# A change to a kernel

A Trainium2 kernel in raw Bass. Each change is traced through the code before it is run; then its result is given, and at the end why.

## The inputs

From the reference program:

~~~python
kernel_name = 'mk_gnn_resnorm_d2_gnn_r8_b397a4'
~~~

The reference program's inputs, by name, type and shape:

~~~text
x: float32 [2500, 256]
src: int32 [80000]
dst: int32 [80000]
edge_attr_64: float32 [80000, 64]
edge_type_8: int32 [80000]
L0_gnn_basis: float32 [4, 256, 256]
L0_gnn_comp: float32 [8, 4]
L0_gnn_loop_weight: float32 [256, 256]
L0_gnn_bias_param: float32 [256]
L1_gnn_W1: float32 [320, 256]
L1_gnn_b1: float32 [256]
L1_gnn_W2: float32 [256, 256]
L1_gnn_b2: float32 [256]
L1_gnn_Wg: float32 [320, 256]
L1_gnn_bg: float32 [256]
L1_gnn_gamma: float32 [256]
L1_gnn_beta: float32 [256]
~~~

## The kernel

This version passes the check below. Parts that the changes do not touch are left out, as marked.

~~~python
from contextlib import ExitStack
import concourse.bass as bass
from concourse import mybir
F32 = mybir.dt.float32
F32R = mybir.dt.float32r
I32 = mybir.dt.int32
ALU = mybir.AluOpType
ACT = mybir.ActivationFunctionType
AX = mybir.AxisListType
P = 128
GROUP = 5
WIDE = 2
QUAD = 4
RING0 = 5
PERIOD = 25
NODES_PER = 4
DRAIN0 = 12
BEAT0 = 12
# ... lines 19 to 25 stand in the diff
    TILES = G * GROUP
    DE = edge_T.shape[0]
    NB, NR = basis.shape[0], comp.shape[0]
    C = D // P
    NT = N // NODE_TILE
    PAIRS = G // 2
    QUADS = G // QUAD
    PER = QUAD * GROUP // WIDE
    CHUNKS = -(-TILES // WIDE)
    NWIN = 2 * QUAD * -(-N // (2 * QUAD * WIN))
# ... lines 36 to 46 stand in the diff
            return ctx.enter_context(nc.sbuf_tensor(name, shape, dt))
        def sem(name):
            return ctx.enter_context(nc.semaphore(name))
        bank = [ctx.enter_context(nc.psum_tensor(f"bank{i}", [P, 512], F32)) for i in range(8)]
        ident = sb("ident", [P, P])
# ... lines 52 to 56 left out
        src_slot = sb("src_slot", [P, RING0, GROUP], I32)
# ... lines 58 to 72 left out
        we_hi = sb("we_hi", [P, 2 * D], F32R)
        we_lo = sb("we_lo", [P, 2 * D], F32R)
# ... lines 75 to 87 left out
        late = sb("late", [1, G])
# ... lines 89 to 91 left out
        with ctx0:
            def sb0(name, shape, dt=F32):
                return ctx0.enter_context(nc.sbuf_tensor(name, shape, dt))
            sumT0 = sb0("sumT0", [P, KB, NPAD])
            x_rows = sb0("x_rows", [P, RING0 * GROUP, D])
            hot = sb0("hot", [P, GROUP, WIN])
            type_hot = sb0("type_hot", [P, GROUP, NR])
            comp_prod = sb0("comp_prod", [P, GROUP, NB, NR])
            comp_e = sb0("comp_e", [P, GROUP, NB])
            x1_s = sb0("x1_s", [P, D])
            xb_s = sb0("xb_s", [P, D])
            with ExitStack() as ctx_i:
                iota_i = ctx_i.enter_context(nc.sbuf_tensor("iota_i", [P, NPAD], I32))
                dst_i = ctx_i.enter_context(nc.sbuf_tensor("dst_i", [P, TILES], I32))
                typ_i = ctx_i.enter_context(nc.sbuf_tensor("typ_i", [P, TILES], I32))
            whot = sb0("whot", [P, 3, GROUP, NB, WIN])
# ... lines 108 to 114 stand in the diff
        msg = sb("msg", [P, QUAD * GROUP, D])
        sum_rows = sb("sum_rows", [P, D])
        f_xb = sb("f_xb", [P, NT, D])
        f_sum = sb("f_sum", [P, C, NODE_TILE])
# ... lines 119 to 124 stand in the diff
        f_rstd = sb("f_rstd", [P, 2, 1])
        f_shift = sb("f_shift", [P, 2, 1])
        ident_set, iota_set, consts = sem("ident_set"), sem("iota_set"), sem("consts")
        edges_in, weights_in = sem("edges_in"), sem("weights_in")
        core_open, core_seeded = sem("core_open"), sem("core_seeded")
        pool_zeroed, floats_ready, iota_ready, rel_ready = (
            sem("pool_zeroed"), sem("floats_ready"), sem("iota_ready"), sem("rel_ready"))
        ext_ready, ext_turned, ext2_ready, span_ready, wide_ready, plan_wide, widest_ready, plan_ready = (
            sem("ext_ready"), sem("ext_turned"), sem("ext2_ready"), sem("span_ready"), sem("wide_ready"),
            sem("plan_wide"), sem("widest_ready"), sem("plan_ready"))
        sums_zero, comp_turned, split_w, w_hi = sem("sums_zero"), sem("comp_turned"), sem("split_w"), sem("w_hi")
        src0_in = [sem(f"src0_in{q}") for q in range(RING0)]
        x_in = [sem(f"x_in{q}") for q in range(RING0)]
        x_used = sem("x_used")
        type_hot_ready, comp_prod_ready, comp_e_ready = (
            sem("type_hot_ready"), sem("comp_prod_ready"), sem("comp_e_ready"))
        hot0_ready, whot_ready, sum0_ready, sum0_added, layer0_summed = (
            sem("hot0_ready"), sem("whot_ready"), sem("sum0_ready"), sem("sum0_added"), sem("layer0_summed"))
        late_ready, late_max_ready, late_flag_ready = sem("late_ready"), sem("late_max_ready"), sem("late_flag_ready")
        xT_in = sem("xT_in")
        staged, mixed, stats_ready, var_ready, std_ready, rstd_ready = (
            sem("staged"), sem("mixed"), sem("stats_ready"), sem("var_ready"), sem("std_ready"), sem("rstd_ready"))
        x1_ready, x1_turned, x1T_ready = sem("x1_ready"), sem("x1_turned"), sem("x1T_ready")
        table_mm, table_ready = sem("table_mm"), sem("table_ready")
        sum1_begun, table_out, xb_ready, xb_out = sem("sum1_begun"), sem("table_out"), sem("xb_ready"), sem("xb_out")
        src1_in = [sem(f"src1_in{q}") for q in range(QUAD)]
        edge_in = [sem(f"edge_in{q}") for q in range(2)]
        edge_hi, edge_split = sem("edge_hi"), sem("edge_split")
        row_in = [sem(f"row_in{q}") for q in range(QUAD * GROUP)]
        z_ready, pre_ready, gate_ready, turned = (
            sem("z_ready"), sem("pre_ready"), sem("gate_ready"), sem("turned"))
        hi_ready, lo_ready, core_ready, msg_ready = (
            sem("hi_ready"), sem("lo_ready"), sem("core_ready"), sem("msg_ready"))
        hot1_ready, sum1_ready, sum1_kept, sum1_turned, sum1_added, layer1_summed = (
            sem("hot1_ready"), sem("sum1_ready"), sem("sum1_kept"), sem("sum1_turned"), sem("sum1_added"),
            sem("layer1_summed"))
        xb_in = sem("xb_in")
        sum_staged, sum_turned, z_normed, gammas_in, r_ready = (
            sem(s) for s in ("sum_staged", "sum_turned", "z_normed", "gammas_in", "r_ready"))
# ... lines 164 to 169 stand in the diff
            return isinstance(v, int)
        def rounds(eng, ring, step):
            for q in range(ring):
                step(q, q, 0)
            with eng.Fori(1, G // ring) as i:
                for q in range(ring):
                    step(q, ring * i + q, i)
            for q in range(G % ring):
                step(q, G - G % ring + q, G // ring)
        def slot0(q):
            return (0, 1, 0, 1, 2)[q % RING0]
        def periods(eng, step):
            for u in range(PERIOD):
                step(u, 0)
            with eng.Fori(1, G // PERIOD) as i:
                for u in range(PERIOD):
                    step(u, i)
            for u in range(DRAIN0):
                step(u, G // PERIOD)
# ... lines 189 to 223 left out
        def beat_at(k, beat, when):
# ... lines 225 to 227 left out
            return beat if not static(beat) or 0 <= beat < QUADS - BEAT0 else None
        def chunk_at(k, i, lag):
            at = k - lag
            if static(i) and not 0 <= PER * i + at < CHUNKS:
                return None
            return PER * i + at, at % PER, i + at // PER
        def chunk_of(tile):
            return tile // WIDE
        def group_at(k, i, lag, tile):
            at = chunk_at(k, i, lag)
            for four in range(QUAD):
                if at and at[1] == chunk_of(four * GROUP + tile):
                    g = QUAD * at[2] + four
                    return None if static(g) and g >= G else (g, four, at[2])
            return None
        def quad_at(k, i, lag):
            if not (at := chunk_at(k, i, lag)):
                return None
            if at[1] == PER - 1:
                return at[2], QUAD
# ... lines 248 to 253 stand in the diff
            return ten * WIDE, slice(ten * WIDE, ten * WIDE + width_of(u))
        def edge_slots(ten):
            return ten * WIDE % (2 * GROUP)
        def msg_slots(u, ten):
            return slice(ten * WIDE, ten * WIDE + width_of(u))
        def row_count(ten, it):
            return 16 * (it + 1)
        def pre_turned(u, ten):
            return bank[ten % 2][:, :].rearrange("p (c e) -> p c e", c=C)[:, :, 0:width_of(u) * P]
        def by_edge(first, u, ten):
            return bank[first + ten % 2][:, 0:width_of(u) * D].rearrange("p (j d) -> p j d", d=D)
        def settle(eng):
            eng.sem_inc(passed, 1)
        def nodes(n):
            return bass.ds(n * NODE_TILE, NODE_TILE)
        block = ctx.enter_context(nc.Block())
        @block.sync
        def _(sp):
            sp.dma_start(dst_i[:, :], dst).then_inc(edges_in, 16)
            sp.dma_start(typ_i[:, :], etype).then_inc(edges_in, 16)
            sp.dma_start(comp_bc[:, :],
                         comp.rearrange("(o r) b -> o (r b)", o=1).to_broadcast([P, NR * NB])).then_inc(edges_in, 16)
            def load_src0(q, g, i):
# ... lines 277 to 309 stand in the diff
        def _(pool):
            pool.memset(ident[:, :], 0.0).then_inc(pool_zeroed, 1)
            pool.iota(iota_i[:, :], [[1, NPAD]], base=0, channel_multiplier=0).then_inc(iota_set, 1)
            pool.wait_ge(pool_zeroed, 1)
            pool.affine_select(out=ident[:, :], in_=ident[:, :], compare_op=ALU.not_equal, fill=1.0,
                               base=0, pattern=[[-1, P]], channel_multiplier=1).then_inc(ident_set, 1)
            def gather_x(q, g, i):
                pool.wait_ge(src0_in[q], 16 * (i + 1))
                if not (static(g) and g < RING0):
                    pool.wait_ge(x_used, g - (RING0 - 1))
                    settle(pool)
                for j in range(GROUP):
                    pool.indirect_dma_start(
                        out=x_rows[:, q * GROUP + j, :], out_offset=None, in_=x,
                        in_offset=bass.IndirectOffsetOnAxis(ap=src_slot[:, q, j:j + 1], axis=0)).then_inc(x_in[q], 16)
            rounds(pool, RING0, gather_x)
            pool.wait_ge(table_out, 16 * NT)
            def gather_rows(four, g, it):
                pool.wait_ge(src1_in[four], 16 * (it + 1))
                settle(pool)
                for j in range(GROUP):
                    at = four * GROUP + j
                    if at % WIDE == 0 and not (static(it) and it == 0):
                        pool.wait_ge(msg_ready, PER * it + at // WIDE - (PER - 1))
# ... lines 334 to 340 left out
        def _(act):
# ... lines 342 to 344 left out
            for k in range(2, KB):
                act.activation(sumT0[:, k, :], zero[:, 0:1].to_broadcast([P, NPAD]), ACT.Copy).then_inc(sums_zero, 1)
# ... lines 347 to 363 left out
            ]:
                act.dma_start(to, at).then_inc(weights_in, 16)
            for c in range(C):
                act.activation(sumT1[:, c, N:NPAD], zero[:, 0:1].to_broadcast([P, NPAD - N]), ACT.Copy).then_inc(sums_zero, 1)
            act.wait_ge(plan_ready, 2)
            widest = act.value_load(span_i[0:1, 0:1], min_val=0, max_val=N)
            T = NODE_TILE
            def begin(n):
                if not (static(n) and n == 0):
                    act.wait_ge(mixed, n)
                act.activation(stage[:, :, :], sumT0[:, :, nodes(n)], ACT.Copy).then_inc(staged, 1)
            def load_xT(n):
                act.dma_start(xT_s[:, :, :], xT[:, :, nodes(n)]).then_inc(xT_in, 16)
            def dense(n):
# ... lines 378 to 385 left out
                act.activation(x1T[:, :, :].rearrange("p c n -> p (c n)"), bank[1][:, 0:C * T],
                               ACT.Copy).then_inc(x1T_ready, 1)
            def store_table(n):
                act.wait_ge(xb_ready, n + 1)
                act.dma_start(xb_dram[nodes(n), :], xb_s[0:T, :]).then_inc(xb_out, 16)
# ... lines 391 to 393 left out
                act.activation(sumT1[:, :, nodes(n)], x1T[:, :, :], ACT.Copy).then_inc(sum1_begun, 1)
            load_xT(0)
            with act.If(widest < WIN):
                def tile(n, i, m):
                    dense(n)
                    if not (static(n) and n == NT - 1):
                        i, m = (i, m + 1) if m < NODES_PER - 1 else (i + 1, 0)
                        before = groups_before(n + 1, i, m)
                        act.wait_ge(sum0_added, min(before, G) if static(before) else before)
# ... lines 403 to 408 left out
                with act.Fori(1, NT // NODES_PER - 1) as i:
                    for m in range(NODES_PER):
                        tile(NODES_PER * i + m, i, m)
                for m in range(NODES_PER):
                    tile(NT - NODES_PER + m, NT // NODES_PER - 1, m)
            with act.Else():
# ... lines 415 to 418 left out
                with act.Fori(1, NT - 1) as n:
                    begin(n)
                    dense(n)
                    store_table(n)
                begin(NT - 1)
                dense(NT - 1)
# ... lines 425 to 434 stand in the diff
                if not (static(beat) and beat == 0):
                    act.wait_ge(sum_turned, beat)
                act.activation(f_sum[:, :, :], sumT1[:, :, nodes(beat)], ACT.Copy).then_inc(sum_staged, 1)
            def deviation(beat):
# ... lines 439 to 445 left out
            def norms(beat):
# ... lines 447 to 452 left out
                if not (static(beat) and beat == NT):
# ... lines 454 to 460 left out
            def layer1(windows):
                def keep(s, wide):
# ... lines 463 to 465 left out
                    act.activation(sum_rows[0:wide, :], bank[6][0:wide, 0:D], ACT.Copy).then_inc(sum1_kept, 1)
                def tick(k, i, beat):
                    if at := chunk_at(k, i, 0):
                        u, ten, _ = at
# ... lines 470 to 477 left out
                    if at := chunk_at(k, i, 0):
                        u, ten, _ = at
                        act.wait_ge(pre_ready, u + 1)
                        gates = rows[:, row_slots(u, ten)[1], D:2 * D]
                        act.activation(gates, gates, ACT.Sigmoid).then_inc(gate_ready, 1)
# ... lines 483 to 486 left out
                        act.activation(by_edge(4, u, ten), b2_bc[:, :].rearrange("p (o d) -> p o d", o=1).to_broadcast(
                            [P, width_of(u), D]), ACT.Copy).then_inc(core_seeded, 1)
# ... lines 489 to 498 left out
                    if windows == 1:
                        if (m := beat_at(k, beat, 9)) is not None:
                            act.wait_ge(sum1_added, QUAD * i)
# ... lines 502 to 528 left out
        def _(pe):
            pe.wait_ge(ident_set, 1)
            pe.wait_ge(ext_ready, 2)
            for s in range(2):
                pe.transpose(bank[s][0:G, 0:P], ext[:, s, 0:G], ident[:, :]).then_inc(ext_turned, 1)
            pe.wait_ge(wide_ready, 2)
            for s in range(2):
                pe.matmul(bank[2 + s][:, 0:G], ext_wide[0:G, s, :], ident[0:G, 0:G]).then_inc(plan_wide, 1)
            pe.wait_ge(plan_ready, 2)
            widest = pe.value_load(span_i[0:1, 0:1], min_val=0, max_val=N)
            T = NODE_TILE
            def mix_x(n):
# ... lines 541 to 549 left out
                for c in range(C):
                    pe.matmul(bank[0][0:T, 0:D], xT_s[:, c, :], loop_sb[:, c, :], start=False, stop=False)
            def mix_sums(n, half):
                if half == 0:
                    pe.wait_ge(staged, n + 1)
                for k in range(half * KB // 2, (half + 1) * KB // 2):
                    last = pe.matmul(bank[0][0:T, 0:D], stage[:, k, :], basis_sb[:, k, :], start=False,
                                     stop=(k == KB - 1))
                if half == 1:
                    last.then_inc(mixed, 1)
            def turn_x1(n):
# ... lines 561 to 563 left out
                for c in range(C):
                    last = pe.transpose(bank[1][:, c * T:(c + 1) * T], x1_s[0:T, c * P:(c + 1) * P], ident[0:T, 0:T])
                last.then_inc(x1_turned, 1)
            def table(n):
                pe.wait_ge(x1T_ready, n + 1)
                if not (static(n) and n == 0):
                    pe.wait_ge(table_ready, n)
# ... lines 571 to 576 stand in the diff
                    if not first:
                        pe.wait_ge(sum0_added, s - 1)
                    for c in range(C):
                        for j in range(GROUP):
                            last = pe.matmul(bank[5 + slot][:, c * NB * WIN:(c + 1) * NB * WIN],
# ... lines 582 to 584 left out
                    last.then_inc(sum0_ready, 1)
                def group(q, g, i):
                    pe.wait_ge(x_in[q], 16 * GROUP * (i + 1))
                    if windows == 1:
                        step(q, slot0(q), g, static(g) and g < 2)
                        return
                    first = static(g) and g == 0
                    settle(pe)
                    if first:
                        for w in range(2):
                            step(q, w, w, True)
                    with pe.Fori(1 if first else 0, windows // 2 - 1) as w:
                        for v in range(2):
                            step(q, v, g * windows + 2 * w + v, False)
# ... lines 599 to 604 stand in the diff
                                      (2, lambda n: mix_sums(n, 1)), (4, turn_x1), (5, table)):
                        if (n := node0_at(u, i, lag)) is not None:
                            work(n)
                def whole(n):
                    mix_x(n)
                    mix_sums(n, 0)
# ... lines 611 to 620 stand in the diff
            with pe.If(widest < WIN):
                layer0(1)
            with pe.Else():
                layer0(NWIN)
            pe.wait_ge(split_w, 4)
            def turn_sums(beat):
# ... lines 627 to 629 left out
                settle(pe)
                for c in range(C):
                    last = pe.transpose(bank[7][0:T, D + c * P:D + (c + 1) * P], f_sum[:, c, :], ident[:, :])
                last.then_inc(sum_turned, 1)
            def layer1(windows):
                def sums(s, groups, first_msg, hots):
# ... lines 636 to 638 left out
                    for j in range(GROUP):
                        for four in range(groups):
                            last = pe.matmul(bank[6][four * WIN:(four + 1) * WIN, 0:D], hot1[:, four, j, :],
                                             msg[:, first_msg(four) + j, :], start=(j == 0), stop=(j == GROUP - 1))
                    last.then_inc(sum1_ready, 1)
                def turn(s, wide):
                    pe.wait_ge(sum1_kept, s + 1)
                    if not (static(s) and s == 0):
                        pe.wait_ge(sum1_added, QUAD * s)
                    settle(pe)
                    for c in range(C):
                        last = pe.transpose(bank[7][:, c * P:c * P + wide], sum_rows[0:wide, c * P:(c + 1) * P],
                                            ident[0:wide, 0:wide])
                    last.then_inc(sum1_turned, 1)
                def edge_products(k, i, lag):
                    u, ten, _ = chunk_at(k, i, lag)
                    width = width_of(u)
                    if at := group_at(k, i, lag, 0):
                        pe.wait_ge(edge_split, 2 * (at[0] + 1))
                    if not (static(u) and u < 2):
                        pe.wait_ge(lo_ready, u - 1)
                        pe.wait_ge(pre_ready, u - 1)
                    at = edge_slots(ten)
                    pair = edge_r[:, :, :].rearrange("p q e -> p (q e)")
# ... lines 663 to 671 stand in the diff
                        last = pe.matmul(to, lhs, we_lo[:, D:2 * D], start=False, stop=True)
                    last.then_inc(z_ready, 1)
                def turn_rows(u, ten, it):
                    at, _ = row_slots(u, ten)
                    width = width_of(u)
                    for j in range(width):
                        pe.wait_ge(row_in[at + j], row_count(ten, it))
                        for c in range(C):
                            to = (c * 2 + j) * P
                            last = pe.matmul(bank[ten % 2][:, to:to + P], rows[:, at + j, c * P:(c + 1) * P],
                                             ident[:, :], is_transpose=True, start=False,
                                             stop=(j == width - 1 and c == C - 1), skip_group_check=True)
                    last.then_inc(turned, 1)
                def second_product(u, ten):
                    pe.wait_ge(lo_ready, u + 1)
                    pe.wait_ge(core_seeded, u + 1)
                    for j in range(width_of(u)):
                        to = bank[4 + ten % 2][:, j * D:(j + 1) * D]
                        for c in range(C):
                            hi = h_hi[:, ten % 2, c, j * P:(j + 1) * P]
# ... lines 692 to 694 left out
                            last = pe.matmul(to, lo, w2_hi[:, c, :], start=False, stop=(c == C - 1),
                                             skip_group_check=True)
                    last.then_inc(core_ready, 1)
                def tick(k, i, beat):
# ... lines 699 to 704 left out
                    if windows == 1 and (at := quad_at(k, i, 2)):
                        s, groups = at
                        pe.wait_ge(msg_ready, PER * s + chunk_of(groups * GROUP - 1) + 1)
                        sums(s, groups, lambda four: GROUP * four, QUAD * s + groups)
                    if windows > 1 and (at := group_at(k, i, 2, GROUP - 1)):
                        g, own, it = at
                        pe.wait_ge(msg_ready, PER * it + chunk_of(own * GROUP + GROUP - 1) + 1)
# ... lines 712 to 730 left out
                for b in range(2):
                    pe.matmul(bank[4 + b][:, :], we_hi[:, 0:P], we_hi[:, :]).then_inc(core_open, 1)
# ... lines 733 to 745 left out
        def _(dve):
# ... lines 747 to 752 left out
            dve.tensor_copy(dst_f[:, :], dst_i[:, :]).then_inc(floats_ready, 1)
            dve.tensor_copy(typ_f[:, :], typ_i[:, :]).then_inc(floats_ready, 1)
            dve.tensor_copy(comp_T[:, :, :], comp_bc[:, :].rearrange("p (r b) -> p b r", r=NR)).then_inc(comp_turned, 1)
            dve.wait_ge(floats_ready, 2)
            by_group = dst_f[:, :].rearrange("p (g j) -> p g j", j=GROUP)
            dve.tensor_reduce(ext[:, 0, 0:G], by_group, AX.X, ALU.min).then_inc(ext_ready, 1)
            dve.tensor_reduce(ext[:, 1, 0:G], by_group, AX.X, ALU.max).then_inc(ext_ready, 1)
            dve.wait_ge(ext_turned, 2)
            dve.tensor_reduce(ext2[0:G, 0:1], bank[0][0:G, 0:P], AX.X, ALU.min).then_inc(ext2_ready, 1)
            dve.tensor_reduce(ext2[0:G, 1:2], bank[1][0:G, 0:P], AX.X, ALU.max).then_inc(ext2_ready, 1)
            dve.wait_ge(ext2_ready, 2)
            dve.tensor_tensor(ext2[0:G, 2:3], ext2[0:G, 1:2], ext2[0:G, 0:1], ALU.subtract).then_inc(span_ready, 1)
            dve.wait_ge(span_ready, 1)
            dve.tensor_copy(ext_wide[0:G, 0, :], ext2[0:G, 0:1].to_broadcast([G, P])).then_inc(wide_ready, 1)
            dve.tensor_copy(ext_wide[0:G, 1, :], ext2[0:G, 2:3].to_broadcast([G, P])).then_inc(wide_ready, 1)
            dve.wait_ge(plan_wide, 2)
            dve.tensor_copy(base_row[0:1, 0:G], bank[2][0:1, 0:G]).then_inc(plan_ready, 1)
            dve.tensor_tensor(dst_rel[:, :].rearrange("p (g j) -> p g j", j=GROUP), by_group,
                              bank[2][:, 0:G].rearrange("p (g o) -> p g o", o=1).to_broadcast([P, G, GROUP]),
                              ALU.subtract).then_inc(rel_ready, 1)
            dve.tensor_reduce(span_f[0:1, 0:1], bank[3][0:1, 0:G], AX.X, ALU.max).then_inc(widest_ready, 1)
            dve.wait_ge(iota_set, 1)
            dve.tensor_copy(iota[:, :], iota_i[:, :]).then_inc(iota_ready, 1)
            dve.wait_ge(iota_ready, 1)
            for i in range(G // PERIOD):
                first = i * NODES_PER * NODE_TILE
                rounds_of = PERIOD // RING0
                dve.tensor_tensor(
# ... lines 781 to 784 left out
                    ALU.subtract).then_inc(late_ready, 1)
            dve.wait_ge(late_ready, G // PERIOD)
# ... lines 787 to 801 left out
            def make_hot(to, g, window, ready):
                shape = [P, GROUP, WIN]
# ... lines 804 to 809 left out
            def layer0(windows):
                def comp_of_edges(g):
# ... lines 812 to 817 left out
                    shape = [P, GROUP, NB, NR]
# ... lines 819 to 824 left out
                    dve.tensor_reduce(comp_e[:, :, :], comp_prod[:, :, :, :], AX.X, ALU.add).then_inc(comp_e_ready, 1)
                    dve.wait_ge(comp_e_ready, g + 1)
                def weigh(slot, g, s, window, first):
# ... lines 828 to 831 left out
                    shape = [P, GROUP, NB, WIN]
                    dve.tensor_tensor(
                        whot[:, slot, :, :, :],
                        hot[:, :, :].rearrange("p j (o w) -> p j o w", o=1).to_broadcast(shape),
                        comp_e[:, :, :].rearrange("p j (b o) -> p j b o", o=1).to_broadcast(shape),
                        ALU.mult).then_inc(whot_ready, 1)
                def add(slot, s, base):
# ... lines 839 to 841 left out
                    to = sumT0[:, :, bass.ds(base, WIN)]
                    dve.tensor_tensor(to, to, bank[5 + slot][:, 0:KB * WIN].rearrange("p (k w) -> p k w", k=KB),
                                      ALU.add).then_inc(sum0_added, 1)
                def release_rows():
                    dve.sem_inc(x_used, 1)
                if windows == 1:
                    def time(u, i):
                        if at := group0_at(u, i):
# ... lines 850 to 861 stand in the diff
                        if u == 0 and static(i) and i == G // PERIOD:
                            dve.wait_ge(sum0_added, G)
                            dve.sem_inc(layer0_summed, 1)
                    periods(dve, time)
                else:
                    def group(q, g, i):
                        comp_of_edges(g)
                        settle(dve)
                        first = static(g) and g == 0
                        if first:
                            for w in range(2):
                                weigh(w, g, w, w, True)
                                add(w, w, w * WIN)
                        with dve.Fori(1 if first else 0, windows // 2) as w:
                            for v in range(2):
                                s = g * windows + 2 * w + v
# ... lines 878 to 883 stand in the diff
                        add_beta(n)
# ... lines 885 to 895 stand in the diff
                dve.tensor_copy(w2_hi[:, :, :], w2[:, :, :]).then_inc(w_hi, 1)
                dve.wait_ge(w_hi, 2)
                dve.tensor_tensor(we_lo[:, :], we[:, :], we_hi[:, :].bitcast(F32), ALU.subtract).then_inc(split_w, 2)
                dve.tensor_tensor(w2_lo[:, :, :], w2[:, :, :], w2_hi[:, :, :].bitcast(F32),
                                  ALU.subtract).then_inc(split_w, 2)
            T = NODE_TILE
            def variance0(n):
                dve.wait_ge(mixed, n + 1)
                dve.bn_stats(stats[0:T, :], bank[0][0:T, 0:D]).then_inc(stats_ready, 1)
                dve.wait_ge(stats_ready, n + 1)
                settle(dve)
                dve.bn_aggr(mv[0:T, :], stats[0:T, :]).then_inc(var_ready, 1)
            def norm0(n):
# ... lines 909 to 913 left out
                dve.tensor_scalar(x1_s[0:T, :], bank[0][0:T, 0:D], mv[0:T, 0:1], rstd[0:T, 0:1], ALU.subtract,
                                  ALU.mult).then_inc(x1_ready, 1)
            def add_beta(n):
                if not (static(n) and n == 0):
                    dve.wait_ge(xb_out, 16 * n)
                dve.wait_ge(x1_ready, n + 1)
                dve.tensor_tensor(xb_s[0:T, :], x1_s[0:T, :], beta_bc[0:T, :], ALU.add).then_inc(xb_ready, 1)
            def table(n):
# ... lines 922 to 924 left out
                dve.tensor_tensor(table_s[0:T, :], bank[2][0:T, :], bx_bc[0:T, :], ALU.add).then_inc(table_ready, 1)
            with dve.If(widest < WIN):
                layer0(1)
            with dve.Else():
                layer0(NWIN)
            dve.wait_ge(sums_zero, KB + C)
# ... lines 931 to 937 stand in the diff
                dve.wait_ge(fstats_ready[h], n + 1)
                settle(dve)
                dve.bn_aggr(f_mv[0:T, h, :], f_stats[0:T, h, :]).then_inc(fvar_ready[h], 1)
            def variance_of_sums(beat):
                dve.wait_ge(sum_turned, beat + 1)
                variance(0, beat, bank[7][0:T, D:2 * D])
# ... lines 944 to 954 left out
            def add_residual(beat):
                dve.wait_ge(gammas_in, beat + 1)
                dve.tensor_tensor(f_z[0:T, :], f_z[0:T, :],
                                  f_xb[0:T, bass.ds(beat, 1), :].rearrange("p o d -> p (o d)"),
                                  ALU.add).then_inc(r_ready, 1)
# ... lines 960 to 968 left out
            def layer1(windows):
# ... lines 970 to 973 left out
                dve.wait_ge(sum1_begun, NT)
# ... lines 975 to 978 left out
                def add(s, four, base, before):
# ... lines 980 to 983 left out
                    to = sumT1[:, :, bass.ds(base, WIN)]
                    turned_rows = bank[7][:, 0:C * P].rearrange("p (c w) -> p c w", c=C)
                    dve.tensor_tensor(to, to, turned_rows[:, :, four * WIN:(four + 1) * WIN],
                                      ALU.add).then_inc(sum1_added, 1)
                def tick(k, i, beat):
                    def weigh_messages(u, ten, it):
                        if ten == 0 and not (static(it) and it == 0):
                            dve.wait_ge(sum1_ready, it if windows == 1 else QUAD * STEPS * it)
                        dve.wait_ge(gate_ready, u + 1)
                        dve.wait_ge(core_ready, u + 1)
                        dve.tensor_tensor(msg[:, msg_slots(u, ten), :], rows[:, row_slots(u, ten)[1], D:2 * D],
                                          by_edge(4, u, ten), ALU.mult).then_inc(msg_ready, 1)
                    if at := chunk_at(k, i, 0):
                        u, ten, it = at
# ... lines 998 to 1006 stand in the diff
                        u, ten, it = at
                        dve.wait_ge(hi_ready, u + 1)
                        half, wide = ten % 2, width_of(u) * P
                        dve.scalar_tensor_tensor(out=h_lo[:, half, :, 0:wide], in0=pre_turned(u, ten), scalar=0.0,
                                                 in1=h_hi[:, half, :, 0:wide].bitcast(F32), op0=ALU.max,
                                                 op1=ALU.subtract).then_inc(lo_ready, 1)
# ... lines 1013 to 1015 left out
                    if windows == 1:
                        if at := group_at(k, i, 3, 0):
                            g, four, it = at
                            spread(four, g, it, None)
                        early, late_two = (5, 6) if static(i) and i == QUADS else (7, 9)
                        if at := quad_at(k, i, early):
                            bases[:] = bases_of(*at)
                            if (m := beat_at(k, beat, PER + k)) is not None:
                                dve.wait_ge(z_normed, m + 1)
                            for four in range(min(at[1], 2)):
                                add(at[0], four, bases[four], QUAD * at[0] + four)
# ... lines 1027 to 1055 left out
                dve.wait_ge(sum1_added, G * windows)
# ... lines 1057 to 1063 left out
                dve.wait_ge(xb_in, 16 * NT)
                if windows == 1:
                    add_residual(NT - 2)
                    variance_of_residual(NT - 2)
                    whole(NT - 1)
                else:
                    whole(0)
                    with dve.Fori(1, NT) as n:
                        whole(n)
                scale_and_shift(NT)
# ... lines 1074 to 1077 left out
def kernel(x, src, dst, edge_attr_64, edge_type_8, L0_gnn_basis, L0_gnn_comp, L0_gnn_loop_weight,
           L0_gnn_bias_param, L1_gnn_W1, L1_gnn_b1, L1_gnn_W2, L1_gnn_b2, L1_gnn_Wg, L1_gnn_bg,
           L1_gnn_gamma, L1_gnn_beta):
    import numpy as np
    import concourse.bacc as bacc
    from concourse.bass_utils import run_bass_kernel_spmd
    x = np.asarray(x)
    N, D = x.shape
    E = np.asarray(src).shape[0]
# ... lines 1087 to 1092 stand in the diff
        "src": laid(np.asarray(src).reshape(tiles // GROUP, GROUP, P).transpose(0, 2, 1)),
# ... lines 1094 to 1099 stand in the diff
        "beta": laid(L1_gnn_beta),
    }
    nc = bacc.Bacc("TRN2", target_bir_lowering=False, num_devices=1)
    args = {name: nc.dram_tensor(f"in_{name}", a.shape, mybir.dt.from_np(a.dtype), kind="ExternalInput").ap()
            for name, a in arrays.items()}
    out = nc.dram_tensor("out_rows", [N, D], F32, kind="ExternalOutput").ap()
    build(nc, **args, out=out)
    r = run_bass_kernel_spmd(nc, [{f"in_{name}": a for name, a in arrays.items()}], core_ids=[0])
    return r.results[0]["out_rows"]
~~~

## The check

Each version is built for the chip and then run in the instruction-level simulator with its race detector on. The run must end, and the outputs must be finite and agree with the reference within bounds. A version can fail by a data race, a semaphore race, a deadlock, NaN or inf, wrong values, a read of memory that it has not written, or a refusal by the build. The simulator fills memory that was never written with NaN and refuses most reads of bytes that still belong to an earlier tile.

## Change 1, to the kernel above

~~~diff
--- before.py
+++ after.py
@@ -19,7 +19,8 @@
 WIN = 32
 NODE_TILE = 125
 EPS = 1e-5
-def build(nc, x, xT, src, dst, etype, edge_T, basis, comp, loop_w, bias0,
+SPILLED = (2, 4, 7, 9)
+def build(nc, x, xT, src, dst, etype, edge_T, edge_spilled_T, basis, comp, loop_w, bias0,
           W1, b1, W2, b2, Wg, bg, gamma, beta, out):
     N, D = x.shape
     G = src.shape[0]
@@ -36,11 +37,14 @@
     STEPS = NWIN // QUAD
     NPAD = NWIN * WIN
     KB = C * NB
+    SPILLS = len(SPILLED) * QUADS
+    assert SPILLS == G - 1
     assert G % QUAD == 1 and NT * NODE_TILE == N and 2 * DE == P and KB == 8
     assert G == NT // NODES_PER * PERIOD and PERIOD == RING0 * (NODES_PER + 1)
     GE = GROUP * P
     h_table = nc.dram_tensor("node_table", [N, 2 * D], F32, kind="Internal").ap()
     xb_dram = nc.dram_tensor("x1_beta_rows", [N, D], F32, kind="Internal").ap()
+    z_dram = nc.dram_tensor("edge_gates", [SPILLS, P, WIDE * D], F32, kind="Internal").ap()
     ctx = ExitStack()
     with ctx:
         def sb(name, shape, dt=F32):
@@ -108,7 +112,10 @@
             stage = sb0("stage", [P, KB, NODE_TILE])
             table_s = sb0("table_s", [P, 2 * D])
             x1T = sb0("x1T", [P, C, NODE_TILE])
-        edge_f = sb("edge_f", [P, 2, GE])
+            e0_f = sb0("e0_f", [DE, WIDE * P])
+            e0_r = sb0("e0_r", [P, WIDE * P], F32R)
+            z0_s = sb0("z0_s", [P, WIDE * D])
+        edge_f = sb("edge_f", [DE, 2, GE])
         edge_r = sb("edge_r", [P, 2, GE], F32R)
         h_hi = sb("h_hi", [P, 2, C, 2 * P], F32R)
         h_lo = sb("h_lo", [P, 2, C, 2 * P], F32R)
@@ -119,6 +126,7 @@
         f_z = sb("f_z", [P, D])
         f_out = sb("f_out", [P, D])
         rows = sb("rows", [P, QUAD * GROUP, 2 * D])
+        z_s = sb("z_s", [P, len(SPILLED), WIDE * D])
         f_stats = sb("f_stats", [P, 2, 6])
         f_mv = sb("f_mv", [P, 2, 2])
         f_std = sb("f_std", [P, 2, 1])
@@ -164,6 +172,9 @@
         fstats_ready, fvar_ready = ([sem(f"{s}{h}") for h in range(2)] for s in ("fstats_ready", "fvar_ready"))
         fstd_ready, frstd_ready, fshift_ready, out_normed = (
             sem(s) for s in ("fstd_ready", "frstd_ready", "fshift_ready", "out_normed"))
+        e0_in, e0_hi, e0_split = sem("e0_in"), sem("e0_hi"), sem("e0_split")
+        z0_ready, z0_kept, z0_out = sem("z0_ready"), sem("z0_kept"), sem("z0_out")
+        z_in = [sem(f"z_in{j}") for j in range(len(SPILLED))]
         passed = sem("passed")
         out_done = sem("out_done")
         def static(v):
@@ -248,6 +259,10 @@
             if static(at[0]) and at[0] == CHUNKS - 1:
                 return at[2], G % QUAD
             return None
+        def spilled(u, ten):
+            return ten in SPILLED and not (static(u) and u >= PER * QUADS)
+        def spill_at(g, lag):
+            return None if static(g) and not 0 <= g - lag < SPILLS else g - lag
         def width_of(u):
             return TILES - WIDE * u if static(u) and u == CHUNKS - 1 else WIDE
         def row_slots(u, ten):
@@ -277,33 +292,65 @@
                 if not (static(g) and g < RING0):
                     sp.wait_ge(x_in[q], 16 * GROUP * i)
                 sp.dma_start(src_slot[:, q, :], src[g, :, :]).then_inc(src0_in[q], 16)
-            rounds(sp, RING0, load_src0)
+            def load_spilled(s):
+                if static(s) and s == 0:
+                    sp.wait_ge(floats_ready, 2)
+                    sp.wait_ge(iota_ready, 1)
+                else:
+                    sp.wait_ge(e0_split, s)
+                sp.dma_start(e0_f[:, :], edge_spilled_T[:, bass.ds(s * WIDE * P, WIDE * P)]).then_inc(e0_in, 16)
+            def store_gates(s):
+                sp.wait_ge(z0_kept, s + 1)
+                sp.dma_start(z_dram[bass.ds(s, 1), :, :].rearrange("o p d -> (o p) d"),
+                             z0_s[:, :]).then_inc(z0_out, 16)
+            def load0(q, g, i):
+                if not (static(g) and g >= G):
+                    load_src0(q, g, i)
+                if (s := spill_at(g, RING0 + 2)) is not None:
+                    store_gates(s)
+                if (s := spill_at(g, RING0)) is not None:
+                    load_spilled(s)
+            for g in range(2 * RING0):
+                load0(g % RING0, g, g // RING0)
+            with sp.Fori(2, G // RING0) as i:
+                for q in range(RING0):
+                    load0(q, RING0 * i + q, i)
+            for g in range(G, SPILLS + RING0 + 2):
+                load0(g % RING0, g, g // RING0)
             sp.wait_ge(layer0_summed, 1)
             sp.wait_ge(staged, NT)
             def load_edges(four, it):
                 g, q = QUAD * it + four, four % 2
                 if not (static(g) and g < 2):
                     sp.wait_ge(edge_split, 2 * (g - 1))
-                for half in range(2):
-                    sp.dma_start(edge_f[half * DE:(half + 1) * DE, q, :],
-                                 edge_T[:, bass.ds(g * GE, GE)]).then_inc(edge_in[q], 16)
+                sp.dma_start(edge_f[:, q, :], edge_T[:, bass.ds(g * GE, GE)]).then_inc(edge_in[q], 16)
                 if not (static(it) and it == 0):
                     for j in range(GROUP):
                         sp.wait_ge(row_in[four * GROUP + j], 16 * it)
                 sp.dma_start(src_slot[:, four, :], src[g, :, :]).then_inc(src1_in[four], 16)
+            def load_gates(j, it):
+                if not (static(it) and it == 0):
+                    sp.wait_ge(pre_ready, PER * it + SPILLED[j] + 1 - PER)
+                sp.dma_start(z_s[:, j, :], z_dram[bass.ds(len(SPILLED) * it + j, 1), :, :].rearrange(
+                    "o p d -> (o p) d")).then_inc(z_in[j], 16)
             def load_nodes(n):
                 sp.dma_start(f_xb[0:NODE_TILE, bass.ds(n, 1), :].rearrange("p o d -> p (o d)"),
                              xb_dram[nodes(n), :]).then_inc(xb_in, 16)
             for four in range(QUAD):
                 load_edges(four, 0)
-            sp.wait_ge(xb_out, 16 * NT)
+                if four == 0:
+                    sp.wait_ge(z0_out, 16 * SPILLS)
+                    sp.wait_ge(xb_out, 16 * NT)
+                load_gates(four, 0)
             with sp.Fori(1, NT + 1) as it:
                 for four in range(QUAD):
                     load_edges(four, it)
+                    load_gates(four, it)
                 load_nodes(it - 1)
             with sp.Fori(NT + 1, QUADS) as it:
                 for four in range(QUAD):
                     load_edges(four, it)
+                    load_gates(four, it)
             load_edges(0, QUADS)
             sp.wait_ge(out_done, 16 * NT)
         @block.gpsimd
@@ -425,10 +472,10 @@
                 store_table(NT - 1)
             def split_hi(four, it):
                 g, q = QUAD * it + four, four % 2
-                act.wait_ge(edge_in[q], 32 * (2 * it + four // 2 + 1))
+                act.wait_ge(edge_in[q], 16 * (2 * it + four // 2 + 1))
                 if not (static(g) and g < 2):
                     act.wait_ge(z_ready, PER * it + chunk_of((four - 1) * GROUP - 1) + 1)
-                act.activation(edge_r[:, q, :], edge_f[:, q, :], ACT.Copy).then_inc(edge_hi, 1)
+                act.activation(edge_r[0:DE, q, :], edge_f[:, q, :], ACT.Copy).then_inc(edge_hi, 1)
             split_hi(0, 0)
             split_hi(1, 0)
             def stage_sums(beat):
@@ -571,6 +618,18 @@
                 for c in range(C):
                     last = pe.matmul(bank[2][0:T, :], x1T[:, c, :], wx[:, c, :], start=(c == 0), stop=(c == C - 1))
                 last.then_inc(table_mm, 1)
+            def spilled_gates(s):
+                if static(s) and s == 0:
+                    pe.wait_ge(split_w, 4)
+                pe.wait_ge(e0_split, s + 1)
+                if not (static(s) and s == 0):
+                    pe.wait_ge(z0_kept, s)
+                for j in range(WIDE):
+                    lhs = e0_r[:, j * P:(j + 1) * P]
+                    to = bank[3][:, j * D:(j + 1) * D]
+                    pe.matmul(to, lhs, we_hi[:, D:2 * D], start=True, stop=False)
+                    last = pe.matmul(to, lhs, we_lo[:, D:2 * D], start=False, stop=True)
+                last.then_inc(z0_ready, 1)
             def layer0(windows):
                 def step(q, slot, s, first):
                     pe.wait_ge(whot_ready, s + 1)
@@ -599,6 +658,8 @@
                     step(q, 0, g * windows + windows - 2, False)
                     step(q, 1, g * windows + windows - 1, False)
                 def time(u, i):
+                    if (s := spill_at(PERIOD * i + u, 2)) is not None:
+                        spilled_gates(s)
                     if at := group0_at(u, i):
                         group(at[1], at[0], PERIOD // RING0 * i + u // RING0)
                     for lag, work in ((0, mix_x), (1, lambda n: mix_sums(n, 0)),
@@ -611,10 +672,15 @@
                     mix_sums(n, 1)
                     turn_x1(n)
                     table(n)
+                def alone(q, g, i):
+                    if (s := spill_at(g, 2)) is not None:
+                        spilled_gates(s)
+                    group(q, g, i)
                 if windows == 1:
                     periods(pe, time)
                 else:
-                    rounds(pe, RING0, group)
+                    rounds(pe, RING0, alone)
+                    spilled_gates(SPILLS - 1)
                     whole(0)
                     with pe.Fori(1, NT) as n:
                         whole(n)
@@ -663,9 +729,10 @@
                     edges = pair[:, at * P:(at + width) * P]
                     for c in range(C):
                         for part in (we_hi, we_lo):
-                            pe.matmul(bank[ten % 2][:, c * 2 * P:(c * 2 + width) * P], part[:, c * P:(c + 1) * P], edges,
-                                      start=(c == 0 and part is we_hi), stop=False, skip_group_check=True)
-                    for j in range(width):
+                            last = pe.matmul(bank[ten % 2][:, c * 2 * P:(c * 2 + width) * P],
+                                             part[:, c * P:(c + 1) * P], edges,
+                                             start=(c == 0 and part is we_hi), stop=False, skip_group_check=True)
+                    for j in range(0 if spilled(u, ten) else width):
                         lhs = pair[:, (at + j) * P:(at + j + 1) * P]
                         to = bank[2 + ten % 2][:, j * D:(j + 1) * D]
                         pe.matmul(to, lhs, we_hi[:, D:2 * D], start=True, stop=False)
@@ -850,12 +917,13 @@
                             g, q = at
                             comp_of_edges(g)
                             weigh(slot0(q), g, g, None, static(g) and g < 2)
+                        if u == 2 and static(i) and i == 0:
+                            split_weights()
                         if not static(i) or 0 < PERIOD * i + u <= G:
                             g = PERIOD * i + u
                             add(slot0(u - 1), g - 1, base_of(g - 1))
                             release_rows()
-                        if u == 8 and static(i) and i == 0:
-                            split_weights()
+                        spill(PERIOD * i + u)
                         for lag, work in ((3, variance0), (4, norm0), (5, add_beta), (6, table)):
                             if (n := node0_at(u, i, lag)) is not None:
                                 work(n)
@@ -878,6 +946,8 @@
                                 weigh(v, g, s, 2 * w + v, False)
                                 add(v, s, (2 * w + v) * WIN)
                         release_rows()
+                        settle(dve)
+                        spill(g)
                     def whole(n):
                         variance0(n)
                         norm0(n)
@@ -885,11 +955,24 @@
                         table(n)
                     split_weights()
                     rounds(dve, RING0, group)
+                    spill(G)
                     dve.wait_ge(sum0_added, G * windows)
                     dve.sem_inc(layer0_summed, 1)
                     whole(0)
                     with dve.Fori(1, NT) as n:
                         whole(n)
+            def spill(g):
+                if (s := spill_at(g, 2)) is not None:
+                    dve.wait_ge(z0_ready, s + 1)
+                    if not (static(s) and s == 0):
+                        dve.wait_ge(z0_out, 16 * s)
+                    dve.tensor_copy(z0_s[:, :], bank[3][:, :]).then_inc(z0_kept, 1)
+                if (s := spill_at(g, 1)) is not None:
+                    dve.wait_ge(e0_in, 16 * (s + 1))
+                    dve.tensor_copy(e0_r[0:DE, :], e0_f[:, :]).then_inc(e0_hi, 1)
+                    dve.wait_ge(e0_hi, s + 1)
+                    dve.tensor_tensor(e0_r[DE:P, :], e0_f[:, :], e0_r[0:DE, :].bitcast(F32),
+                                      ALU.subtract).then_inc(e0_split, 1)
             def split_weights():
                 dve.wait_ge(weights_in, 16 * 16)
                 dve.tensor_copy(we_hi[:, :], we[:, :]).then_inc(w_hi, 1)
@@ -931,7 +1014,7 @@
             def split_lo(g, q, half):
                 dve.wait_ge(edge_hi, g + 1)
                 at = slice(half * GE // 2, (half + 1) * GE // 2)
-                dve.tensor_tensor(edge_r[DE:P, q, at], edge_f[DE:P, q, at], edge_r[DE:P, q, at].bitcast(F32),
+                dve.tensor_tensor(edge_r[DE:P, q, at], edge_f[:, q, at], edge_r[0:DE, q, at].bitcast(F32),
                                   ALU.subtract).then_inc(edge_split, 1)
             def variance(h, n, of):
                 dve.bn_stats(f_stats[0:T, h, :], of).then_inc(fstats_ready[h], 1)
@@ -998,9 +1081,15 @@
                         at, slots = row_slots(u, ten)
                         for j in range(width_of(u)):
                             dve.wait_ge(row_in[at + j], row_count(ten, it))
-                        dve.wait_ge(z_ready, u + 1)
                         gates = rows[:, slots, D:2 * D]
-                        dve.tensor_tensor(gates, by_edge(2, u, ten), gates, ALU.add).then_inc(pre_ready, 1)
+                        if spilled(u, ten):
+                            j = SPILLED.index(ten)
+                            dve.wait_ge(z_in[j], 16 * (it + 1))
+                            z = z_s[:, j, :].rearrange("p (j d) -> p j d", d=D)
+                        else:
+                            dve.wait_ge(z_ready, u + 1)
+                            z = by_edge(2, u, ten)
+                        dve.tensor_tensor(gates, z, gates, ALU.add).then_inc(pre_ready, 1)
                     if at := chunk_at(k, i, 2):
                         weigh_messages(*at)
                     if at := chunk_at(k, i, 0):
@@ -1087,6 +1176,10 @@
     tiles = E // P
     def laid(a):
         return np.ascontiguousarray(np.asarray(a))
+    per = QUAD * GROUP // WIDE
+    bodies = tiles // (QUAD * GROUP)
+    in_steps = np.asarray(edge_attr_64)[:bodies * per * WIDE * P].reshape(bodies, per, WIDE * P, -1)
+    spilled_steps = in_steps[:, list(SPILLED)]
     arrays = {
         "x": laid(x),
         "xT": laid(x.T.reshape(D // P, P, N).transpose(1, 0, 2)),
@@ -1094,6 +1187,7 @@
         "dst": laid(np.asarray(dst).reshape(tiles, P).T),
         "etype": laid(np.asarray(edge_type_8).reshape(tiles, P).T),
         "edge_T": laid(np.asarray(edge_attr_64).T),
+        "edge_spilled_T": laid(spilled_steps.transpose(3, 0, 1, 2).reshape(spilled_steps.shape[3], -1)),
         "basis": laid(L0_gnn_basis), "comp": laid(L0_gnn_comp), "loop_w": laid(L0_gnn_loop_weight),
         "bias0": laid(L0_gnn_bias_param), "W1": laid(L1_gnn_W1), "b1": laid(L1_gnn_b1), "W2": laid(L1_gnn_W2),
         "b2": laid(L1_gnn_b2), "Wg": laid(L1_gnn_Wg), "bg": laid(L1_gnn_bg), "gamma": laid(L1_gnn_gamma),
~~~

### Trace

1. Hunks in order.
- `SPILLED`, a new argument `edge_spilled_T`, `SPILLS`, an assert, DRAM `z_dram`.
- `e0_f`, `e0_r`, `z0_s` added to the layer-0 scope. `edge_f` shrinks to DE partitions. `z_s` is added after `rows`.
- Semaphores `e0_in`, `e0_hi`, `e0_split`, `z0_ready`, `z0_kept`, `z0_out`, `z_in[4]`.
- Helpers `spilled`, `spill_at`.
- sync: `load_spilled`, `store_gates`, `load_gates`, one edge DMA instead of two.
- ACT: `edge_in` count 16, output `edge_r[0:DE]`.
- PE: `spilled_gates` into bank 3. Gate products are skipped in layer 1 for spilled chunks.
- DVE: `split_weights` moves to u==2, `spill` is added, `split_lo` reads partitions 0:DE, the gate add reads `z_s`.
- Host: `edge_spilled_T` is packed.

2. Sizes. The asserts and the G-column transposes fit D=256, C=2, NB=4, DE=64, with G=125, NT=20, N=2500, TILES=625, QUADS=31, PER=10, CHUNKS=313. `SPILLS` = 4*31 = 124 = G-1. NPAD=2560.

3. Do the new layer-0 buffers land on live bytes? `iota_i`, `dst_i`, `typ_i` take 10240+2500+2500 = 15240 B, released before `whot`. `whot` 7680, `stage` 4000, `table_s` 2048 and `x1T` 1000 end at 14728. `e0_f` is then about 14728..15752, over the tail of `typ_i`. `load_spilled(0)` waits `floats_ready` 2 and `iota_ready` 1, which follow the reads of `typ_i`, `dst_i` and `iota_i`. `e0_r` and `z0_s` lie above. The layer-0 scope grows by 4096 B. The exact total needs omitted declarations; the visible buffers suggest roughly 200 KiB against 208, so no overflow is shown.

4. Does `z_s` overwrite something live? With `edge_f`, `edge_r`, `h_hi`, `h_lo`, `msg`, `sum_rows`, `f_xb`, `f_sum`, `f_z`, `f_out`, `rows` before it, it starts near 104 KB and ends near 113 KB. Beneath are the tail of `x_rows`, `hot`, the comp buffers, `x1_s`, `xb_s` and part of `whot`. Sync has waited `layer0_summed`, `staged` NT, `z0_out` 16*SPILLS and `xb_out` 16*NT. The last closes `xb_s`. ACT issues the final store after `dense(NT-1)`, whose `x1T` copy needs the x1 transposes, so PE is done with `x1_s`. `layer0_summed` closes `hot`, `whot` and `x_rows`. The shifted `f_stats` and its neighbours fall in `whot`, also finished.

5. Sync counts in layer 0. `load0(5)` issues `load_spilled(0)`. `load0(7)` issues `store_gates(0)` and then `load_spilled(2)`. The dynamic loop covers g=10..124, with s at most 119 for loads and 117 for stores. The tail g=125..130 gives loads 120..123 and stores 118..123. Nothing is missed or out of range.

6. Is each buffer protected over one step? `e0_f`: the reload waits `e0_split` s, after both DVE reads. `e0_r`: at `spill(g)` DVE first waits `z0_ready` g-1, so PE has finished step g-2 before step g-1 is written. The subtraction waits `e0_hi` s+1. Bank 3: PE waits `z0_kept` s before rewriting. `z0_s`: DVE waits `z0_out` 16*s. Only one DMA is in flight on each of `e0_in` and `z0_out`, so 16-counts are unambiguous.

7. Can layer 0 stop? At time g PE needs `e0_split` g-1 and `z0_kept` g-2, both from `spill(g-1)`. DVE at time g needs `z0_ready` g-1 from the head of PE time g. For g=2, `split_w` 4 is raised before `spill(2)`, since `split_weights` was moved ahead; at the old u==8 it would be too late. A node's `mix_sums` waits `staged`, hence `sum0_added`. If PE sits in time t, DVE can still finish `spill(t)` and reach `add` at t+1, because `add` stands before `spill`. Sync at `load0(g)` needs only DVE time g-5, while DVE time g-4 needs what `load0(g)` supplies. Middle trip g=60: store 53 waits `z0_kept` 54, made at DVE time 55; load 55 waits `e0_split` 55, same time. No cycle appears, though some node timings are in omitted lines.

8. Last trips: `spill(124)` splits s=123 and keeps 122. PE at 125 does 123 and `spill(125)` keeps it. Times 126 and up yield None. In the wide branch `alone(124)` does 122, then `spilled_gates(123)` and `spill(G)` finish.

9. Bank 3 at its borders. Before: the planning reduce reads it, but PE's first write follows `e0_split` 1 on DVE. After: layer-1 chunk 1 writes bank 3 after `edge_split` 2, incremented by a DVE instruction far behind the last `z0_kept`. The Trainium skill's PSUM page calls VectorE's queue strict FIFO, which orders them. The two column halves each open with start=True, but the first group has already closed, and clearing bits leaves data.

10. `spilled_gates` operands: `e0_r` full 128 partitions, hi in 0:64, lo in 64:128, both written before `e0_split`. DVE's two SBUF inputs both start at partition 0; only the output starts at 64. The Trainium skill's VectorE page ties its hang to differing input quadrants, so that is clear. F32R outputs go through DVE or ACT as before.

11. Edge loads in layer 1: one DMA gives 16 per group. For g=4it+four ACT waits 16*(2it+four//2+1): g=0 gives 16, g=2 gives 32, g=4 gives 48. Correct. DVE writing `edge_r[DE:P]` without ACT's earlier write: it waits `edge_hi`, and ACT waited `z_ready` for group g-2, so PE's old reads are over.

12. `z_ready` on spilled chunks: `last` is now bound to the final pre-product, so each chunk still increments once, after its edge reads. Skipping the gate product leaves banks 2 and 3 unused in that chunk. The tail u=310..312 is static and unspilled for both PE and DVE, including ten=2, width 1.

13. `load_gates`: j=0, it=1 waits `pre_ready` 3, the read of chunk 2. it=30, j=3 waits 300, chunk 299. Could this starve edge loads? `load_edges(2, it)` follows `pre_ready` 10it-5, while `split_hi` of that group waits `z_ready` 10it+3, later. Group 4it+1 is loaded after 10it-7, ahead of its use. The first waits on `z0_out` and `xb_out` depend on no edge group. No deadlock.

14. Values: host packing orders columns as (body, spilled step, edge), so s=4it+j is chunk 10it+SPILLED[j]. Bank layout (j d) matches the `z_s` view. The DRAM readback waits all 124 stores.

15. Weighing: no fault follows. The riskiest new accesses are the `z_s` load over layer-0 bytes, closed by `sp.wait_ge(xb_out, 16 * NT)` with `layer0_summed`, and bank 3's reuse, closed by `pe.wait_ge(z0_kept, s)`. The remaining doubt is omitted timing lines and space. The forecast is a pass.

Verdict before the run: it passes the check (chance of passing: 82 in 100).

### Result

The version passed the check. It also gave the right result on a Trainium2 chip.

## Why change 1 passed

A near version failed with a data race:

~~~text
RaceCondition: Single-core race (core 0)
WRITE(z_s) without proper synchronization with prior op READ(xb_s) that updates xb_out to 320, but this WRITE only waited on xb_out >= 304. Both are SDMA packets (numbered per (queue, engine) ring, over the whole run, in the order their producers registered them): prior is packets on HWDGE queue of Activation (qActDynamicHW) engines 0,1,2,3,4 (#74 on engine 0); current is packets on HWDGE queue of SP (qSPDynamicHW) engines 0,1,2,3,4,5,6,7,8,9,10,11,12,13,14,15 (#384 on engine 0): different DMA queues, and nothing but a waited semaphore orders packets across queues. Remedy: wait the earlier DMA [cut]
[cut]
~~~

From that version to this one:

~~~diff
--- before.py
+++ after.py
@@ -337,9 +337,10 @@
                 sp.dma_start(f_xb[0:NODE_TILE, bass.ds(n, 1), :].rearrange("p o d -> p (o d)"),
                              xb_dram[nodes(n), :]).then_inc(xb_in, 16)
-            sp.wait_ge(z0_out, 16 * SPILLS)
             for four in range(QUAD):
                 load_edges(four, 0)
+                if four == 0:
+                    sp.wait_ge(z0_out, 16 * SPILLS)
+                    sp.wait_ge(xb_out, 16 * NT)
                 load_gates(four, 0)
-            sp.wait_ge(xb_out, 16 * NT)
             with sp.Fori(1, NT + 1) as it:
                 for four in range(QUAD):
~~~

The easiest place to break is the first `load_gates`. Counted per partition from the start of the layer-0 scope, `z_s` starts near byte 104424 and ends near 112616 by the visible sizes, so its later slots lie over layer-0 `x1_s`, `xb_s` and part of `whot`. `xb_s` is still the source of an ACT-queue store when layer 0 ends. Neither `layer0_summed`, `staged` nor `z0_out` counts that store. Only `sp.wait_ge(xb_out, 16 * NT)` does, and it now stands before the first `load_gates(four, 0)`.

The near version issued four gate loads first and waited `xb_out` after them. Its message says exactly this: WRITE(z_s) against READ(xb_s), which raises `xb_out` to 320 = 16*20, with only 304 = 16*19 waited. The 304 is likely inherited from `dve.wait_ge(xb_out, 16 * n)` in `add_beta` at n=19. The two DMAs run on the Activation and SP queues. The message states the deciding rule, that nothing but a waited semaphore orders packets across queues. The Trainium skill's DMA page agrees.

Elsewhere single buffers are closed by `pe.wait_ge(z0_kept, s)` for bank 3, `dve.wait_ge(z0_out, 16 * s)` for `z0_s` and `sp.wait_ge(e0_split, s)` for `e0_f`.

The trace in hindsight. The forecast was right. Step 4 decided it: it laid `z_s` over `x1_s`, `xb_s` and `whot`, and named the `xb_out` wait as what closes `xb_s`; the near version's message confirms this. Recounted: `z_s` about 104424 to 112616, `e0_f` about 14728 to 15752 (counted from the start of `whot`, not of the scope), load0 tail loads 120..123 and stores 118..123, `pre_ready` 3 and 300, `edge_in` 16, 32, 48. Step 3's "roughly 200 KiB against 208" is an estimate resting on left-out declarations; the successful build settles that space suffices. Step 7's remark on node timings rested on left-out lines, and the completed run settles that no deadlock occurs there.

To carry over. When a new buffer reuses bytes of an earlier phase, lay out the offsets and check that the full completion count of every DMA still reading those bytes is waited before the first write, especially when the two DMAs are on different queues.
